# A change to a kernel

A Trainium2 kernel in raw Bass. Each change is traced through the code before it is run; then its result is given, and at the end why.

## The inputs

From the reference program:

~~~python
kernel_name = 'mk_gnn_ffn_d2_gnn_r8_1fa3ff'
~~~

The reference program's inputs, by name, type and shape:

~~~text
x: float32 [3750, 512]
src: int32 [60000]
dst: int32 [60000]
edge_type_8: int32 [60000]
edge_weight: float32 [60000]
L0_gnn_Wfc: float32 [8, 64, 512]
L0_gnn_Wa: float32 [8, 128]
L0_gnn_w1: float32 [256, 512]
L0_gnn_b1: float32 [256]
L0_gnn_w2: float32 [512, 256]
L0_gnn_b2: float32 [512]
L0_gnn_ln_g: float32 [512]
L0_gnn_ln_b: float32 [512]
L0_ffn_gate_weight: float32 [512, 16]
L0_ffn_w1: float32 [16, 512, 512]
L0_ffn_b1: float32 [16, 512]
L0_ffn_w2: float32 [16, 512, 512]
L0_ffn_b2: float32 [16, 512]
L1_gnn_W: float32 [512, 512]
L1_gnn_a_src: float32 [8, 64]
L1_gnn_a_dst: float32 [8, 64]
L1_gnn_et_emb: float32 [8, 8]
L1_gnn_ln_gamma: float32 [512]
L1_gnn_ln_beta: float32 [512]
L1_ffn_Wr: float32 [8, 512]
L1_ffn_br: float32 [8]
L1_ffn_W1: float32 [8, 512, 256]
L1_ffn_b1: float32 [8, 256]
L1_ffn_W2: float32 [8, 256, 512]
L1_ffn_b2: float32 [8, 512]
~~~

## The kernel

This version passes the check below. Parts that the changes do not touch are left out, as marked.

~~~python
from contextlib import ExitStack
import concourse.bass as bass
from concourse import mybir
F32 = mybir.dt.float32
BF16 = mybir.dt.bfloat16
I32 = mybir.dt.int32
ALU = mybir.AluOpType
ACT = mybir.ActivationFunctionType
AX = mybir.AxisListType.X
P = 128
N = 3750
D = 512
KC = D // P
NT = -(-N // P)
NPAD = NT * P
H, DH = 8, 64
E = 60000
CH = 16
GE = 256
J = GE // P
GC = 15
CL = GC * GE
EPAD = CH * CL
NG = EPAD // GE
NGR = -(-E // GE)
SB = 2 * GE
TBLK = 5
HD = D // 2
GS = GC - 2 * TBLK + 1
PB = GC - GS
HELD = GS - 1
SBT = 6
LEAD = 4
DR = 5
PICKS = CH * TBLK
PICKS_BEFORE = (3, 0)
TURNS_AT = ({**{28 + 3 * n: ("d", n) for n in range(10)}, **{58 + 3 * n: ("d", 11 + n) for n in range(4)}, 76: ("d", 10), **{m: ("g", i) for i, m in enumerate((4, 9, 14, 45, 60, 70))}},
            {**{4 + 4 * n: ("d", n) for n in range(10)}, **{44 + 4 * n: ("d", 11 + n) for n in range(4)}, 78: ("d", 10), **{m: ("g", i) for i, m in enumerate((2, 7, 21, 37, 53, 74))}})
OH = 4
HT = NT // 2
STEPS = NGR + NT - 1
OPEN = 4
# ... lines 43 to 48 stand in the diff
WIDE_FROM = 128
WIDE_GROUP = 104
HD = D // 2
GP = NG // 2
WORD = 256
PAD_DST = NPAD - 1
EPS = 1e-5
BIG = 1.0e30
TB = 3
NB = NT // TB
BT = TB * P
DFF0 = 256
E0 = 16
CAP = N // E0 * 2
Q0 = 4
PQ = CAP // Q0
E1, DFF1 = 8, 256
F1 = DFF1 // P
MT = (2 * N + E1 * (P - 1)) // P
NEVER = 9999.0
assert PB == 2 * TBLK - 1 and all(len(a) == GC + GS for a in TURNS_AT) and HT * H <= P and HT * 2 == NT
assert NT % TB == 0 and MT % TB == 0 and NGR < WORD and GP <= P and J == 2 and PQ * Q0 == CAP and NG >= NGR and P * CH * GC * J == EPAD
class Chain:
    def __init__(self, eng, sem):
        self.eng, self.sem, self.base, self.k, self.i, self.per = eng, sem, 0, 0, None, 0
    def enter(self, i, per):
        self.base, self.k, self.i, self.per = self.base + self.k, 0, i, per
    def leave(self, rounds):
        assert self.k == self.per, (self.k, self.per)
        self.base, self.k, self.i = self.base + rounds * self.per, 0, None
    def __call__(self, ins):
        self.k += 1
        ins.then_inc(self.sem, 1)
        if self.i is None:
            self.eng.wait_ge(self.sem, self.base + self.k)
        else:
            self.eng.wait_ge(self.sem, self.i * self.per + (self.base + self.k))
def wait_here(eng, sem, value, passed):
    eng.wait_ge(sem, value)
# ... lines 88 to 92 left out
def setup(k):
    nc = k.nc
    with ExitStack() as ctx:
        sem = lambda n: nc.alloc_semaphore(name="setup_" + n)
# ... lines 97 to 149 left out
def normalise(k, out, t):
    return k.nc.vector.tensor_scalar(out, k.x[:, t, :], k.mv[:, t, 0:1], k.rstd[:, bass.ds(t, 1)], ALU.subtract, ALU.mult)
def front(k, name, layer, I, w_dram, a_src_dram, a_dst_dram):
    nc = k.nc
    slope = 0.01 if layer == 0 else 0.2
    with ExitStack() as ctx:
        sem = lambda n: nc.alloc_semaphore(name=name + n)
# ... lines 157 to 178 left out
        pick_width = lambda b: pick_cols(b).stop - b * SB
        early = sb("early", [P, 2 * S], BF16)
        w = sb("w", [P, KC, D], F32)
        z = sb("z", [P, 2, D], F32)
        hn, a_b = (early[:, n * 2 * 2 * D:(n + 1) * 2 * 2 * D].bitcast(F32).rearrange("p (a d) -> p a d", a=2) for n in range(2))
        late_rows = edge[:, 2, 0:S].bitcast(BF16)
        row_slots = [a.rearrange("p (r n) -> p r n", r=2) for a in (early[:, :], late_rows)]
        onehot = w[:, :, :].rearrange("p c n -> p (c n)").bitcast(BF16).rearrange("p (u a n) -> p u a n", u=OH, a=2)
        masked = z
        hn_t = lambda c, at: (k.alpha[:, at] if c == KC - 1 else edge[:, c, at])
        bounds = edge[:, 0:2, :].rearrange("p a n -> p (a n)").bitcast(BF16).rearrange("p (a n) -> p a n", a=4)
        PREV, NEXT, TO_FIRST, TO_LAST = range(4)
        bn = sb("bn", [P, 2, SBT, 6], F32)
        table = sb("table", [P, 3, NT, H], BF16)
        s_src, s_dst_nodes = sb("s_src", [P, NT, H], F32), sb("s_dst", [P, NT, H], F32)
        room = d[:, KC * D:]
        rest = room[:, 0:NT * H].rearrange("p (t h) -> p t h", h=H)
        by_kind = room[:, NT * H:NT * H + P].rearrange("p (c h) -> p c h", h=H)
        et = room[:, NT * H + P:NT * H + P + H]
        spare = room[:, NT * H + P + H:]
        wa = spare[:, 0:KC * 2 * H].rearrange("p (c n) -> p c n", c=KC)
        incl, std = (spare[:, KC * 2 * H + n * NT:KC * 2 * H + (n + 1) * NT] for n in range(2))
        picked = d[:, (GC - HELD) * GE:]
        g_d = edge[:, 2, S:S + DR * GE].rearrange("p (r j n) -> p r j n", r=DR, j=J)
        cc = sb("cc", [P, 3, 2, CH], F32)
        pen = sb("pen", [P, 3], F32)
        carry = sb("carry", [H, CH + 2], F32)
        carry_sum = sb("carry_sum", [H, CH + 2], F32)
        flags = wide[:, 0:CL].bitcast(BF16).rearrange("p (a n) -> p a n", a=2)
        group_of = w[:, 0:2, 0:STEPS]
        if layer == 0:
            dst_rows = k.columns[0:GP, :, :].rearrange("p n j -> p (n j)")[:, 0:2 * GE].rearrange("p (a n) -> p a n", a=2)
        rows = sb("rows", [H, CH], F32)
        back = sb("back", [P, CH], F32)
        init = sb("init", [P, 1], F32)
        loaded, chain_sem, scan_chain = sem("loaded"), sem("chain"), sem("scan_chain")
        x_padded, x_loaded = sem("x_padded"), [sem(f"x_loaded{b}") for b in range(NT // SBT)]
        lists_loaded, dst_loaded, parts_ready, parts_stored = sem("lists_loaded"), sem("dst_loaded"), sem("parts_ready"), sem("parts_stored")
        filled, table_filled, onehots_made, onehots_used, hist_ready, ranks_ready, first_ready = (
            sem("filled"), sem("table_filled"), sem("onehots_made"), sem("onehots_used"), sem("hist_ready"), sem("ranks_ready"), sem("first_ready"))
        var_ready, std_ready, hn_ready, hn_turned, hn_t_ready = (
            sem("var_ready"), sem("std_ready"), sem("hn_ready"), sem("hn_turned"), sem("hn_t_ready"))
        wa_ready, scored, s_copied, s_stored, scattered, table_ready = (
            sem("wa_ready"), sem("scored"), sem("s_copied"), sem("s_stored"), sem("scattered"), sem("table_ready"))
        z_ready, z_copied, z_stored = sem("z_ready"), sem("z_copied"), [sem(f"z_stored{u}") for u in range(2)]
        gathered = [sem(f"gathered{n}") for n in range(GS * J)]
        turned, turn_copied = sem("turned"), sem("turn_copied")
        d_loaded = [sem(f"d_loaded{r}") for r in range(DR)]
        keys_loaded, tiles_loaded = ([sem(f"{n}_loaded{u}") for u in range(2)] for n in ("keys", "tiles"))
        onehot_ready, selected, mask_done, block_done = sem("onehot_ready"), sem("selected"), sem("mask_done"), sem("block_done")
        wide_loaded, bounds_ready, bounds_stored, bounds_loaded = (
            sem("wide_loaded"), sem("bounds_ready"), sem("bounds_stored"), sem("bounds_loaded"))
        kinds_loaded, kinds_ready, kinds_spread, mod_read = sem("kinds_loaded"), sem("kinds_ready"), sem("kinds_spread"), sem("mod_read")
        to_pe, from_pe, to_act, from_act = sem("to_pe"), sem("from_pe"), sem("to_act"), sem("from_act")
        back_pe, back_out, back_act = sem("back_pe"), sem("back_out"), sem("back_act")
        rows_loaded, columns_ready, columns_made, wide_read, flags_ready, logs_in, logs_out = (
            sem(n) for n in ("rows_loaded", "columns_ready", "columns_made", "wide_read", "flags_ready", "logs_in", "logs_out"))
        SG = 4
        NSG = -(-NT // SG)
        group_tiles = lambda g: range(g * SG, min(NT, (g + 1) * SG))
        s_t = d[0:2 * H, (GC - HELD) * GE:(GC - HELD) * GE + 2 * SG * P].rearrange("s (u n) -> s u n", u=2)
        s_taken, s_turned = sem("s_taken"), sem("s_turned")
        G0 = PB
        block_cols = lambda g: slice(g * GE, (g + 1) * GE)
        picked_at = lambda i, j: slice((i % HELD * J + j) * P, (i % HELD * J + j + 1) * P)
        sums = [k.ps[n] for n in (7, 2, 3, 4, 1)]
        MP = -(-CL // 512)
        piece = lambda m: slice(m * 512, min(CL, (m + 1) * 512))
        turns_at = TURNS_AT[layer]
        turn_order = [turns_at[m] for m in sorted(turns_at)]
        with nc.Block() as block:
            @block.sync
            def _(sp):
                def load_x(b):
                    rows = I["x"] if layer == 0 else k.x_rows
                    last = NT // SBT - 1
                    full = SBT - 1 if layer == 0 and b == last else SBT
                    sp.dma_start(k.x[:, b * SBT:b * SBT + full, :],
                                 rows[b * SBT * P:(b * SBT + full) * P, :].rearrange("(t p) d -> p t d", p=P)).then_inc(x_loaded[b], 16)
                    if layer == 0 and b == last:
                        sp.wait_ge(x_padded, 1)
                        sp.dma_start(k.x[0:N - (NT - 1) * P, NT - 1, :], rows[(NT - 1) * P:N, :]).then_inc(x_loaded[b], 16)
                load_x(0)
                sp.dma_start(w[:, :, :], w_dram.rearrange("(c p) n -> p c n", p=P)).then_inc(loaded, 16)
                sp.dma_start(a_b[:, 0, :], a_src_dram.partition_broadcast(P)).then_inc(loaded, 16)
                sp.dma_start(a_b[:, 1, :], a_dst_dram.partition_broadcast(P)).then_inc(loaded, 16)
                for b in range(1, NT // SBT):
                    load_x(b)
                if layer == 0:
# ... lines 268 to 270 left out
                    sp.dma_start(k.src_chunks[:, :], I["src_chunks"][:, G0 * J * CH:]).then_inc(lists_loaded, 16)
# ... lines 272 to 284 left out
                    sp.dma_start(et[:, :], I["et_by_kind"]).then_inc(kinds_loaded, 16)
                sp.wait_ge(s_copied, 2)
                sp.dma_start(k.src_scores.rearrange("(t p) h -> p t h", p=P), s_src[:, :, :]).then_inc(s_stored, 16)
                keys, tiles = (a.rearrange("(c f) -> c f", c=CH)[:, 0:S] for a in (k.src_key, k.src_tile))
                def load_rows(c):
                    if c >= 2:
                        sp.wait_ge(onehot_ready, (c - 1) * TBLK)
                    sp.dma_start(row_slots[c % 2][:, 0, :], keys[c].partition_broadcast(P)).then_inc(keys_loaded[c % 2], 16)
                    if c >= 2:
                        sp.wait_ge(mask_done, (c - 1) * TBLK)
                    sp.dma_start(row_slots[c % 2][:, 1, :], tiles[c].partition_broadcast(P)).then_inc(tiles_loaded[c % 2], 16)
                if layer == 1:
                    load_rows(0)
                for n in range(NT):
                    if layer == 0 and n == 4:
                        sp.wait_ge(parts_ready, 1)
                        sp.dma_start(k.src_key.rearrange("(p n) -> p n", p=P), split[:, 0, :]).then_inc(parts_stored, 16)
                        sp.dma_start(k.src_tile.rearrange("(p n) -> p n", p=P), split[:, 1, :]).then_inc(parts_stored, 16)
                    if layer == 0 and n == 10:
                        sp.wait_ge(parts_stored, 32)
                        load_rows(0)
                    sp.wait_ge(z_copied, n + 1)
                    sp.dma_start(k.z_rows.rearrange("(t p) d -> t p d", p=P)[n], z[:, n % 2, :]).then_inc(z_stored[n % 2], 16)
                sp.wait_ge(z_ready, NT)
                load_rows(1)
                load_rows(2)
                load_rows(3)
                if layer == 1:
                    sp.dma_start(bounds, k.run_bounds.rearrange("a p n -> p a n")).then_inc(bounds_loaded, 16)
                for c in range(4, CH):
                    load_rows(c)
                if layer == 0:
                    sp.wait_ge(bounds_ready, 4)
                    sp.dma_start(k.run_bounds.rearrange("a p n -> p a n"), bounds).then_inc(bounds_stored, 16)
            @block.gpsimd
            def _(pool):
                def pick(i):
                    if i >= HELD:
                        pool.wait_ge(turned, turn_order.index(("g", i - HELD)) + 1)
# ... lines 324 to 329 stand in the diff
                if layer == 0:
                    nc.gpsimd.memset(k.x[:, NT - 1, :], 0.0).then_inc(x_padded, 1)
                    nc.gpsimd.memset(z[:, :, :], -BIG).then_inc(filled, 1)
                    pool.wait_ge(lists_loaded, 32)
                if layer == 0:
                    pool.wait_ge(s_stored, 16)
                else:
                    pool.wait_ge(s_copied, 2)
                for i in range(PICKS_BEFORE[layer]):
                    pick(i)
                if layer == 0:
# ... lines 341 to 346 stand in the diff
                    pool.wait_ge(s_stored, 16)
                for i in range(PICKS_BEFORE[layer], GS):
                    pick(i)
            @block.vector
            def _(dve):
                v = nc.vector
                chain = Chain(dve, chain_sem)
                def stats(b):
                    dve.wait_ge(x_loaded[b], 32 if layer == 0 and b == NT // SBT - 1 else 16)
                    for j in range(SBT):
                        ins = v.bn_stats(bn[:, b % 2, j, :], k.x[:, b * SBT + j, :])
                    chain(ins)
                    for j in range(SBT):
                        ins = v.bn_aggr(k.mv[:, b * SBT + j, :], bn[:, b % 2, j, :])
                    ins.then_inc(var_ready, 1)
                def norm(b):
                    dve.wait_ge(std_ready, b + 1)
                    chain(v.reciprocal(k.rstd[:, b * SBT:(b + 1) * SBT], std[:, b * SBT:(b + 1) * SBT]))
                    for j in range(SBT):
                        n = b * SBT + j
                        if n >= 2:
                            dve.wait_ge(hn_turned, n - 1)
                        normalise(k, hn[:, n % 2, :], n).then_inc(hn_ready, 1)
                stats(0)
                stats(1)
                norm(0)
                dve.wait_ge(loaded, 48)
                prod = d[:, 0:KC * D].rearrange("p (c n) -> p c n", c=KC)
                for s in range(2):
                    chain(v.tensor_tensor(prod, w[:, :, :], a_b[:, s, :].unsqueeze(1).to_broadcast([P, KC, D]), ALU.mult))
                    ins = v.tensor_reduce(wa[:, :, s * H:(s + 1) * H], prod.rearrange("p c (h d) -> p c h d", h=H), AX, ALU.add)
                    if s == 0:
                        chain(ins)
                ins.then_inc(wa_ready, 1)
                for b in range(1, NT // SBT):
                    if b + 1 < NT // SBT:
                        stats(b + 1)
                    norm(b)
                dve.wait_ge(s_turned, NSG)
                scores = k.ps[5][:, 0:NT * 2 * H].rearrange("p (t s h) -> p t s h", t=NT, s=2)
                v.tensor_copy(s_src[:, :, :], scores[:, :, 0, :]).then_inc(s_copied, 1)
                v.tensor_copy(s_dst_nodes[:, :, :], scores[:, :, 1, :]).then_inc(s_copied, 1)
                dve.wait_ge(s_copied, 2)
# ... lines 390 to 396 left out
                ins.then_inc(table_ready, 1)
# ... lines 398 to 509 left out
            def _(pe):
# ... lines 511 to 517 left out
                def score(g):
# ... lines 519 to 525 left out
                    mm.then_inc(scored, 1)
# ... lines 527 to 539 left out
                def count(b):
                    pe.wait_ge(onehots_made, b + 1)
                    for t in range(TO):
                        mm = nc.tensor.matmul(k.ps[5][:, 0:NT], oh_lo[:, b % 2, t, :], oh_hi[:, b % 2, t, :],
                                              start=(b == 0 and t == 0), stop=(b == NOH - 1 and t == TO - 1))
                    mm.then_inc(onehots_used, 1)
                for n in range(LEAD):
                    turn(n)
                pe.wait_ge(wa_ready, 1)
                for n in range(NT):
                    if n + LEAD < NT:
                        turn(n + LEAD)
                    if n % SG == SG - 1 or n == NT - 1:
                        score(n // SG)
                        if n >= SG:
                            turn_scores(n // SG - 1)
                turn_scores(NSG - 1)
                for n in range(NT):
                    if n >= 2:
                        pe.wait_ge(z_copied, n - 1)
                    for c in range(KC):
                        mm = nc.tensor.matmul(k.ps[3 + n % 2][:, :], hn_t(c, slice(n * P, (n + 1) * P)), w[:, c, :], start=(c == 0), stop=(c == KC - 1))
                    mm.then_inc(z_ready, 1)
                    if layer == 0 and n >= 2:
                        count(n - 2)
                    if layer == 1 and n >= 6 and n % 3 == 0 and n // 3 - 2 < MP:
                        spread_kinds(n // 3 - 2)
                if layer == 0:
                    for b in range(NT - 2, NOH):
                        count(b)
                    pe.wait_ge(hist_ready, 1)
                    nc.tensor.matmul(k.ps[6][:, 0:NT], k.before[:, :], hist, start=True, stop=True)
                    nc.tensor.matmul(k.ps[6][:, P:P + NT], k.ones[:, :], hist, start=True, stop=True).then_inc(ranks_ready, 1)
                    pe.wait_ge(first_ready, 1)
                pe.wait_ge(table_ready, 1)
                pe.wait_ge(z_copied, NT)
                if layer == 1:
                    pe.wait_ge(mod_read, MP)
                parts = table[:, :, :, :].rearrange("p s (a t) h -> p s a (t h)", a=2)
                def turn_block(m):
                    kind, n = turn_order[m]
                    if kind == "g":
                        for j in range(J):
                            pe.wait_ge(gathered[n * J + j], 16 * CH)
                    else:
                        pe.wait_ge(d_loaded[n % DR], (n // DR + 1) * 32)
                    if m >= 1:
                        pe.wait_ge(turn_copied, m)
                    for j in range(J):
                        block_in = picked[:, picked_at(n, j)] if kind == "g" else g_d[:, n % DR, j, :]
                        mm = nc.tensor.transpose(k.ps[0][:, j * P:(j + 1) * P], block_in, k.ident[:, :])
                    mm.then_inc(turned, 1)
                for m in range(PICKS + 1):
                    if m < PICKS:
                        pe.wait_ge(onehot_ready, m + 1)
                        if m >= 2:
                            pe.wait_ge(mask_done, m - 1)
                        wide_b = pick_width(m % TBLK)
                        for part in range(3):
                            for half in range(2):
                                mm = nc.tensor.matmul(k.ps[5 + m % 2][0:HT * H, 0:wide_b], parts[:, part, half, :], onehot[:, m % OH, half, 0:wide_b],
                                                      start=(part == 0 and half == 0), stop=(part == 2 and half == 1))
                        mm.then_inc(selected, 1)
                    if m in turns_at:
                        turn_block(turn_order.index(turns_at[m]))
                    if m >= 1:
                        c, b = (m - 1) // TBLK, (m - 1) % TBLK
                        pe.wait_ge(mask_done, m)
                        at = HT * H - c * H
                        nc.tensor.matmul(sums[b][:, 0:pick_width(b)], k.spread[0:HT * H, at:at + P], masked[0:HT * H, (m - 1) % 2, 0:pick_width(b)],
                                         start=(c == 0), stop=(c == CH - 1)).then_inc(block_done, 1)
                if layer == 0:
                    pe.wait_ge(columns_ready, 1)
                    for j in range(J):
                        out = k.ps[5 + j][:, 0:STEPS]
                        for a in range(2):
                            nc.tensor.matmul(out, dst_rows[:, a, j * P:(j + 1) * P], group_of[0:GP, a, :], start=(a == 0), stop=False)
                        mm = nc.tensor.matmul(out, k.ones[0:1, :], base_row[0:1, :], start=False, stop=True)
                    mm.then_inc(columns_made, 1)
            @block.scalar
            def _(act):
                first = k.first_scores[0:EPAD].rearrange("(c g j p) h -> g j p c h", c=CH, g=GC, j=J)
                def root(b):
                    act.wait_ge(var_ready, b + 1)
                    nc.scalar.activation(std[:, b * SBT:(b + 1) * SBT], k.mv[:, b * SBT:(b + 1) * SBT, 1], ACT.Sqrt, bias=k.eps[:, 0:1]).then_inc(std_ready, 1)
                def load_dst(n):
                    for j in range(J):
                        act.dma_start(g_d[:, n % DR, j, :].rearrange("p (c h) -> p c h", c=CH), first[n, j]).then_inc(d_loaded[n % DR], 16)
                def take_scores(g):
                    w_ = len(group_tiles(g)) * P
                    act.wait_ge(scored, g + 1)
                    if g == 0:
                        act.wait_ge(wa_ready, 1)
                    if g >= 2:
                        act.wait_ge(s_turned, g - 1)
                    nc.scalar.copy(s_t[:, g % 2, 0:w_], k.ps[2 + g % 2][0:2 * H, 0:w_]).then_inc(s_taken, 1)
                root(0)
                root(1)
                for n in range(NT):
                    at = slice(n * P, (n + 1) * P)
                    if n % SBT == 0 and n // SBT + 1 < NT // SBT and n > 0:
                        root(n // SBT + 1)
                    act.wait_ge(hn_turned, n + 1)
                    turned_x = k.ps[n % 2].rearrange("p (c n) -> p c n", c=KC)
                    nc.scalar.copy(edge[:, :, at], turned_x[:, 0:KC - 1, :])
                    nc.scalar.copy(k.alpha[:, at], turned_x[:, KC - 1, :]).then_inc(hn_t_ready, 1)
                    if n >= LEAD and (n - LEAD) % SG == SG - 1:
                        take_scores((n - LEAD) // SG)
                for g in range((NT - LEAD) // SG, NSG):
                    take_scores(g)
                for n in range(NT):
                    act.wait_ge(z_ready, n + 1)
                    if n >= 2:
                        act.wait_ge(z_stored[n % 2], 16 * (n // 2))
                    elif layer == 0:
                        act.wait_ge(table_filled, 16)
                    nc.scalar.copy(z[:, n % 2, :], k.ps[3 + n % 2][:, :]).then_inc(z_copied, 1)
                act.wait_ge(z_ready, NT)
                if layer == 0:
                    act.wait_ge(first_ready, 1)
                else:
                    act.wait_ge(mod_read, MP)
                for m, (kind, n) in enumerate(turn_order):
                    if (kind, n) == ("d", 0):
                        act.wait_ge(scattered, 16 * NT)
                        for r in range(DR):
                            load_dst(r)
                    act.wait_ge(turned, m + 1)
                    out = d[:, block_cols(n)] if kind == "d" else e[:, block_cols(G0 + n)]
                    nc.scalar.copy(out, k.ps[0][:, 0:GE]).then_inc(turn_copied, 1)
                    if kind == "d" and n + DR < GC:
                        load_dst(n + DR)
                for b in range(TBLK):
                    act.wait_ge(block_done, (CH - 1) * TBLK + b + 1)
                    nc.scalar.copy(e[:, pick_cols(b)], sums[b][:, 0:pick_width(b)])
        PIECES = 5
        PW = CL // PIECES
        PT = PW // P
        av = k.alpha[:, :].rearrange("p (c g j h) -> p c g j h", c=CH, g=GC, j=J)
        TURNS = GC * J
        TG = 4
        TGS = -(-TURNS // TG)
        TR = 4
        turns_of = lambda u: range(u * TG, min(TURNS, (u + 1) * TG))
        backwards_of, values_of = (False, False, True, False, True), (0, 0, 1, 2, 1)
        ag = av.rearrange("p c g j h -> p (g j) c h")
        def take_back(copy, u):
            own = turns_of(u)
            return copy(ag[:, own.start:own.stop, :, :], k.ps[2 + u % TR][:, 0:len(own) * P].rearrange("p (n c h) -> p n c h", c=CH, h=H))
        with nc.Block() as block:
            @block.sync
            def _(sp):
                sp.wait_ge(bounds_stored if layer == 0 else bounds_loaded, 16)
            @block.vector
            def _(dve):
                v = nc.vector
                chain = Chain(dve, scan_chain)
                turns = [0]
                def scan(out, vals, backwards):
                    step = -1 if backwards else 1
                    near, far = (NEXT, TO_LAST) if backwards else (PREV, TO_FIRST)
                    chain(v.tensor_tensor_scan(out[:, ::step], bounds[:, near, ::step], vals[:, ::step], -BIG, ALU.add, ALU.max))
                    end = out[:, 0:1] if backwards else out[:, CL - 1:CL]
                    v.tensor_scalar(cc[:, int(backwards), 0, :], k.chunk_sel[:, 1:CH + 1], end, None, ALU.mult).then_inc(to_pe, 1)
                    turns[0] += 1
                    dve.wait_ge(from_pe, turns[0])
                    cv = carry[:, 1:CH + 1]
                    chain(v.tensor_copy(rows[:, :], k.ps[0][0:H, CH:2 * CH]))
# ... lines 708 to 817 left out
def aggregate(k, name, layer):
    nc = k.nc
    with ExitStack() as ctx:
        sem = lambda n: nc.alloc_semaphore(name=name + n)
        sb = lambda n, s, d: ctx.enter_context(nc.sbuf_tensor(name + n, s, d))
        zg = sb("zg", [P, SLOTS, J, D], F32)
# ... lines 824 to 830 left out
        gathered = [[sem(f"gathered{r}_{j}") for j in range(J)] for r in range(SLOTS)]
        lanes = k.banks[:, OPEN + 1, 0:P]
        scales = k.banks[:, 6:8, :].rearrange("p b n -> p (b n)")
        slot = lambda g: (g + 1) % SLOTS
# ... lines 835 to 845 left out
        with nc.Block() as block:
# ... lines 847 to 850 left out
                def begin(t):
                    if layer == 0:
                        nc.scalar.copy(bank(t), k.zero_bf[:, 0:1].to_broadcast([P, D])).then_inc(zeroed, 1)
                    else:
                        nc.scalar.activation(bank(t), k.x[:, t, :], ACT.Identity, bias=shift[:, t:t + 1], scale=k.rstd[:, t:t + 1]).then_inc(zeroed, 1)
                def moments(t):
                    chain(nc.scalar.activation(k.res_shift[:, t:t + 1], total[:, t:t + 1], ACT.Copy, scale=-1.0 / D))
                    chain(nc.scalar.activation(bank(t), k.acc_all[:, t, :], ACT.Square, bias=k.res_shift[:, t:t + 1], accum_out=squares[:, t:t + 1]))
                if layer == 0:
                    act.sem_inc(zeroed, OPEN)
                else:
                    act.wait_ge(shift_ready, 1)
                    act.wait_ge(cleared, 1)
                    for t in range(OPEN):
                        begin(t)
                for t in range(NT):
                    if t < NT - 1:
                        act.wait_ge(summed, act.value_load(k.tile_end[0:1, t:t + 1], min_val=1, max_val=STEPS))
                    else:
                        act.wait_ge(summed, STEPS)
                    sums = dict(accum_out=total[:, t:t + 1]) if layer == 1 else {}
                    nc.scalar.activation(k.acc_all[:, t, :], bank(t), ACT.Copy, **sums).then_inc(evicted, 1)
                    act.wait_ge(evicted, t + 1)
                    if layer == 1:
                        moments(t)
                    if t + OPEN < NT:
                        begin(t + OPEN)
                if layer == 1:
                    nc.scalar.activation(squares, squares, ACT.Sqrt, bias=k.eps[:, 0:1], scale=1.0 / D).then_inc(std_ready, 1)
            @block.gpsimd
            def _(pool):
                for g in range(NGR):
                    r = slot(g)
                    if g >= SLOTS:
                        pool.wait_ge(slot_free, g - SLOTS + 1)
                    for j in range(J):
                        n = g * J + j
                        pool.indirect_dma_start(zg[:, r, j, :], None, k.z_rows[:, :],
                                                bass.IndirectOffsetOnAxis(k.src_groups[:, n:n + 1], 0)).then_inc(gathered[r][j], 16)
# ... lines 890 to 895 stand in the diff
            def _(dve):
                v = nc.vector
                def load_scales(b):
                    g, wide = b * SCALE_BLOCK, min(SCALE_BLOCK, NGR - b * SCALE_BLOCK) * J * H
                    at = g % SCALE_RING * J * H
                    return v.tensor_copy(scales[:, at:at + wide], k.alpha[:, g * J * H:g * J * H + wide]).then_inc(scales_ready, 1)
                def make_onehot(n):
                    if onehot_before(n) >= 0:
                        dve.wait_ge(summed, onehot_before(n) + 1)
                    v.tensor_tensor(onehot_at(n), lanes.unsqueeze(1).to_broadcast([P, J, P]), bcast_last(k.columns[:, n, :], P),
                                    ALU.is_equal).then_inc(onehot_ready, 1)
                if layer == 1:
                    v.scalar_tensor_tensor(shift, k.mv[:, :, 0], -1.0, k.rstd[:, :], ALU.mult, ALU.mult).then_inc(shift_ready, 1)
                v.tensor_copy(lanes, k.iota).then_inc(lanes_copied, 1)
                load_scales(0)
                dve.wait_ge(lanes_copied, 1)
                made = 0
                for g in range(NGR):
                    upto = min(STEPS, g + min(look(g), 3 + 3 * g))
                    for n in range(made, upto):
                        make_onehot(n)
                    made = upto
                    if g % SCALE_BLOCK == 0:
                        dve.wait_ge(scales_ready, g // SCALE_BLOCK + 1)
                    if g % SCALE_BLOCK == SCALE_BLOCK // 2 and g + SCALE_BLOCK // 2 < NGR:
                        load_scales(g // SCALE_BLOCK + 1)
                    for j in range(J):
                        dve.wait_ge(gathered[slot(g)][j], (g // SLOTS + 1) * 16)
                    z = zg[:, slot(g), :, :].rearrange("p j (h d) -> p (j h) d", h=H)
                    at = g % SCALE_RING * J * H
                    v.tensor_tensor(z, z, bcast_last(scales[:, at:at + J * H], DH), ALU.mult).then_inc(msg_ready, 1)
                for n in range(made, STEPS):
                    make_onehot(n)
                if layer == 1:
                    dve.wait_ge(std_ready, 1)
                    v.reciprocal(k.res_rstd, squares).then_inc(inverse_ready, 1)
                    dve.wait_ge(inverse_ready, 1)
                    v.tensor_tensor(k.res_shift[:, :], k.res_shift[:, :], k.res_rstd, ALU.mult)
            @block.tensor
            def _(pe):
# ... lines 936 to 942 left out
                def places(group, tile):
                    return nc.snap(group & (SLOTS - 1), [mybir.EngineType.PE]), nc.snap(tile & (OPEN - 1), [mybir.EngineType.PE])
                group, tile = word(0)
                at, bank = places(group, tile)
                for n in range(STEPS):
# ... lines 948 to 950 left out
                    for j in range(J):
                        mm = nc.tensor.matmul(k.banks[:, bass.ds(bank, 1), :].rearrange("p a n -> p (a n)"), onehot_at(n)[:, j, :],
                                              zg[:, bass.ds(at, 1), j, :].rearrange("p a n -> p (a n)"), start=False, stop=True, skip_group_check=True)
# ... lines 954 to 998 left out
def finish_layer0(k, I):
    nc = k.nc
    name = "fin0_"
    with ExitStack() as ctx:
        sem = lambda n: nc.alloc_semaphore(name=name + n)
# ... lines 1004 to 1027 left out
        y_turned, x_turned, h_ready, h_done, o_ready, o_read, x_ready, xn_ready, scored, x_stored, xn_stored = (
            sem(n) for n in ("y_turned", "x_turned", "h_ready", "h_done", "o_ready", "o_read", "x_ready", "xn_ready", "scored", "x_stored", "xn_stored"))
        with nc.Block() as block:
# ... lines 1031 to 1083 left out
            def _(act):
# ... lines 1085 to 1114 left out
                for n in range(NB):
# ... lines 1116 to 1126 left out
                    if n >= 1:
                        if n >= 2:
                            act.wait_ge(scored, n - 1)
# ... lines 1130 to 1140 left out
                act.wait_ge(scored, NB - 1)
                take(x_turned, NB - 1, x_t, at)
            @block.tensor
            def _(pe):
# ... lines 1145 to 1172 left out
                def logits(n, at):
# ... lines 1174 to 1178 left out
                    mm.then_inc(scored, 1)
# ... lines 1180 to 1205 left out
def finish_layer1(k, I):
    nc = k.nc
    name = "fin1_"
    with ExitStack() as ctx:
        sem = lambda n: nc.alloc_semaphore(name=name + n)
# ... lines 1211 to 1219 left out
        loaded, x_stored, chain_sem, hn_ready, x_ready, xn_ready, x_turned, turn_copied, scored = (
            sem(n) for n in ("loaded", "x_stored", "chain", "hn_ready", "x_ready", "xn_ready", "x_turned",
                             "turn_copied", "scored"))
        moments_ready, std2_ready = sem("moments_ready"), sem("std2_ready")
        std2 = sb("std2", [P, TB], F32)
        with nc.Block() as block:
# ... lines 1226 to 1255 left out
            def _(act):
# ... lines 1257 to 1261 left out
                def take(n):
                    if n > 0:
                        act.wait_ge(scored, n)
# ... lines 1265 to 1285 left out
            def _(pe):
                pe.wait_ge(loaded, 48)
                for n in range(NB):
# ... lines 1289 to 1300 left out
                    mm.then_inc(scored, 1)
def choose_tokens(k, I):
    nc = k.nc
    name = "choose_"
    with ExitStack() as ctx:
        sem = lambda n: nc.alloc_semaphore(name=name + n)
# ... lines 1307 to 1343 left out
        with nc.Block() as block:
# ... lines 1345 to 1353 left out
            def _(dve):
# ... lines 1355 to 1383 left out
                with dve.Fori(0, 15) as b:
                    chain.enter(b, per)
                    bits = step_bits[:, bass.ds(b, 1), :].rearrange("p a d -> p (a d)")
                    low = step_bits[:, bass.ds(b, 1), 0:1].rearrange("p a d -> p (a d)")
# ... lines 1388 to 1466 left out
def experts0(k, I):
# ... lines 1468 to 1471 left out
    with ExitStack() as ctx:
        sem = lambda n: nc.alloc_semaphore(name=name + n)
# ... lines 1474 to 1487 left out
        gathered = [sem(f"gathered{u}") for u in range(U)]
# ... lines 1489 to 1494 left out
        b1_col = lambda e, f: b1[:, :, :].rearrange("p e f -> p (e f)")[:, bass.ds(e * F + f, 1)]
        gate_col = lambda e, q: k.slot_gate[:, :, :].rearrange("p e q -> p (e q)")[:, bass.ds(e * Q0 + q, 1)]
        tokens = k.slot_token[:, :, :].rearrange("p e q -> p (e q)")
        gates = k.slot_gate[:, :, :].rearrange("p e q -> p (e q)")
        with nc.Block() as block:
# ... lines 1500 to 1510 left out
            def _(pool):
                def gather(n, u):
                    wait_here(pool, gather_tok_ready, n + 1, passed)
                    for q in range(Q0):
                        pool.indirect_dma_start(xg[:, u, q, :], None, k.hn_rows[:, :],
                                                bass.IndirectOffsetOnAxis(gather_tok[:, u, q:q + 1], 0)).then_inc(gathered[u], 16)
                def body(i, last):
                    for u in range(U):
# ... lines 1519 to 1522 left out
                        for q in range(Q0):
                            pool.indirect_dma_start(k.x_rows[:, :], bass.IndirectOffsetOnAxis(add_tok[:, u, q:q + 1], 0),
# ... lines 1525 to 1533 left out
            def _(dve):
                v = nc.vector
                chain = Chain(dve, chain_sem)
                def place_list(n, b):
                    at = k.place[:, :, :].rearrange("p e t -> p (e t)")[:, bass.ds(n * NT, NT)]
                    v.tensor_tensor(placed[:, b], bcast_last(at, PQ), k.iota_bf[:, 0:PQ].unsqueeze(1).to_broadcast([P, NT, PQ]),
                                    ALU.is_equal).then_inc(placed_ready, 1)
                def read_list(n, b):
                    dve.wait_ge(list_copied, n + 1)
                    at = bass.ds(n * Q0, Q0)
# ... lines 1544 to 1547 left out
                def body(i, lists, last):
                    for u in range(U):
# ... lines 1550 to 1554 left out
                        v.tensor_copy(add_tok[:, u, :], tokens[:, bass.ds(e * Q0, Q0)]).then_inc(add_tok_ready, 1)
                        dve.wait_ge(w_loaded[u], i * 48 + 48)
                        for q in range(Q0):
                            dve.wait_ge(y_ready, i * (U * Q0) + (u * Q0 + q + 1))
                            if q == 0 and not last:
                                v.tensor_copy(gather_tok[:, u, :], tokens[:, bass.ds(e * Q0 + U * Q0, Q0)]).then_inc(gather_tok_ready, 1)
# ... lines 1561 to 1609 left out
            def _(pe):
                def turn(n, u, i, h_count):
                    pe.wait_ge(gathered[u], i * (16 * Q0) + 16 * Q0)
# ... lines 1613 to 1620 left out
                def sum_list(n, bank, b):
                    pe.wait_ge(placed_ready, n + 1)
                    for t in range(NT):
                        mm = nc.tensor.matmul(k.ps[bank][0:PQ, 0:Q0 * 5], placed[:, b, t, :],
                                              k.by_quarter[:, bass.ds(n, 1), t, :, :].rearrange("p a q f -> p (a q f)"),
# ... lines 1626 to 1666 left out
def route1(k, I):
    nc = k.nc
    name = "route1_"
    with ExitStack() as ctx:
        sem = lambda n: nc.alloc_semaphore(name=name + n)
# ... lines 1672 to 1837 left out
def experts1(k, I):
    nc = k.nc
    name = "exp1_"
    with ExitStack() as ctx:
        sem = lambda n: nc.alloc_semaphore(name=name + n)
# ... lines 1843 to 1851 left out
        turned, x_t_ready, g_ready, h_ready, gelu_done, h_turned, h_t_ready, y_ready, y_done, gate_ready, y_scaled, landed, passed = (
            sem(n) for n in ("turned", "x_t_ready", "g_ready", "h_ready", "gelu_done", "h_turned", "h_t_ready",
                             "y_ready", "y_done", "gate_ready", "y_scaled", "landed", "passed"))
# ... lines 1855 to 1857 left out
        with nc.Block() as block:
            @block.sync
            def _(sp):
                sp.sem_inc(landed, TB)
                with sp.Fori(0, R) as i:
                    for j in range(TB):
                        sp.wait_ge(added[j], i * 16 + 16)
                        sp.sem_inc(landed, 1)
            @block.gpsimd
            def _(pool):
                def gather(n):
                    pool.indirect_dma_start(xin[:, n % TB, :], None, k.routed_rows[:, :],
                                            bass.IndirectOffsetOnAxis(k.slot_tokens[:, n:n + 1], 0)).then_inc(x_loaded[n % TB], 16)
                def scatter(n):
                    wait_here(pool, landed, pool.value_load(k.scatter_after[0:1, n:n + 1], min_val=TB, max_val=MT + TB), passed)
                    pool.wait_ge(y_scaled, TB + n + 1)
                    pool.indirect_dma_start(k.out[:, :], bass.IndirectOffsetOnAxis(k.slot_rows[:, n:n + 1], 0),
# ... lines 1875 to 1884 left out
            def _(dve):
# ... lines 1886 to 1892 left out
                def body(i, last):
                    expert = [dve.value_load(k.tile_expert[0:1, bass.ds(i * TB + j, 1)], min_val=0, max_val=E1 - 1) for j in range(TB)]
                    for j in range(TB):
                        dve.wait_ge(g_ready, i * TB + (j + 1 + TB))
                        v.tensor_tensor(h[:, j, :], k.ps[3 + j][:, 0:DFF1], b1[:, bass.ds(expert[j], 1), :].rearrange("p a n -> p (a n)"),
# ... lines 1898 to 1902 left out
                    for j in range(TB):
                        ins = v.tensor_copy(gate[:, j:j + 1], gates[:, j, bass.ds(expert[j], 1)])
# ... lines 1905 to 1908 left out
                    for j in range(TB):
                        dve.wait_ge(y_ready, i * TB + (j + 1))
                        dve.wait_ge(landed, i * TB + (j + 1))
                        v.tensor_tensor(y[:, j, :], k.ps[3 + j][:, :], b2[:, bass.ds(expert[j], 1), :].rearrange("p a n -> p (a n)"),
# ... lines 1913 to 1930 left out
            def _(pe):
# ... lines 1932 to 1938 left out
                def body(i, last):
                    expert = [pe.value_load(k.tile_expert[0:1, bass.ds(i * TB + j, 1)], min_val=0, max_val=E1 - 1) for j in range(TB)]
                    for j in range(TB):
                        pe.wait_ge(x_t_ready, i * TB + (j + 1 + TB))
                        pe.wait_ge(y_done, i * TB + (j + 1))
                        for c in range(KC):
                            mm = nc.tensor.matmul(k.ps[3 + j][:, 0:DFF1], x_t[:, j, c, :], w1[:, bass.ds(expert[j], 1), c, :].rearrange("p a n -> p (a n)"),
# ... lines 1946 to 1954 left out
                    for j in range(TB):
                        pe.wait_ge(h_t_ready, i * TB + (j + 1))
                        for f in range(F1):
                            mm = nc.tensor.matmul(k.ps[3 + j][:, :], h_t[:, j, f, :], w2[:, bass.ds(expert[j], 1), f, :].rearrange("p a n -> p (a n)"),
# ... lines 1959 to 1979 left out
def build(nc, I, out):
    k = Core()
    k.nc = nc
    with ExitStack() as ctx:
# ... lines 1984 to 2000 left out
        k.before = sb("before", [P, P], F32)
# ... lines 2002 to 2023 left out
        k.src_chunks = sb("src_chunks", [P, GS * J * CH], I32)
# ... lines 2025 to 2051 left out
def kernel(**inputs):
# ... lines 2053 to 2061 left out
    arrays = {
        "x": a["x"],
        "src_groups": by_group(src), "src_chunks": by_chunk(src), "dst_groups": by_group(dst),
# ... lines 2065 to 2082 left out
    I = {n: nc.dram_tensor("in_" + n, v.shape, mb.dt.from_np(v.dtype), kind="ExternalInput").ap() for n, v in arrays.items()}
# ... lines 2084 to 2087 left out
~~~

## The check

Each version is built for the chip and then run in the instruction-level simulator with its race detector on. The run must end, and the outputs must be finite and agree with the reference within bounds. A version can fail by a data race, a semaphore race, a deadlock, NaN or inf, wrong values, a read of memory that it has not written, or a refusal by the build. The simulator fills memory that was never written with NaN and refuses most reads of bytes that still belong to an earlier tile.

## Change 1, to the kernel above

~~~diff
--- before.py
+++ after.py
@@ -43,6 +43,8 @@
 SCALE_BLOCK = 16
 SCALE_RING = 64
 SLOTS = 8
+UNDER_WAY = 2
+SCORES_UNDER_WAY = 4
 LOOK = NT - SLOTS
 RING = LOOK + 5
 WIDE = RING + 7
@@ -324,6 +326,9 @@
                     for j in range(J):
                         for c in range(CH):
                             n = (i * J + j) * CH + c
+                            if n >= SCORES_UNDER_WAY:
+                                landed = n - SCORES_UNDER_WAY
+                                pool.wait_ge(gathered[landed // CH], (landed % CH + 1) * 16)
                             at = picked_at(i, j).start + c * H
                             pool.indirect_dma_start(picked[:, at:at + H], None, k.src_scores[:, :],
                                                     bass.IndirectOffsetOnAxis(k.src_chunks[:, n:n + 1], 0)).then_inc(gathered[i * J + j], 16)
@@ -341,6 +346,8 @@
                     pool.wait_ge(first_ready, 1)
                     pool.wait_ge(table_filled, 16)
                 for n in range(NT):
+                    if n >= SCORES_UNDER_WAY:
+                        pool.wait_ge(scattered, (n - SCORES_UNDER_WAY + 1) * 16)
                     pool.indirect_dma_start(k.first_scores[:, :], bass.IndirectOffsetOnAxis(k.first_edge[:, n:n + 1], 0),
                                             s_dst_nodes[:, n, :], None).then_inc(scattered, 16)
                 if layer == 1:
@@ -890,6 +897,8 @@
             @block.sync
             def _(sp):
                 for n in range(NGR - SLOTS):
+                    landed = n + SLOTS - UNDER_WAY
+                    sp.wait_ge(gathered[slot(landed)][0], (landed // SLOTS + 1) * 16)
                     sp.wait_ge(summed, sp.value_load(k.group_freed[0:1, n:n + 1], min_val=1, max_val=STEPS))
                     sp.sem_inc(slot_free, 1)
             @block.vector
~~~

### Trace

1. The diff, hunk by hunk.
   - Hunk 1 adds the constants `UNDER_WAY = 2` and `SCORES_UNDER_WAY = 4`.
   - Hunk 2, in `pick` of `front`, adds a pool wait on `gathered[landed // CH]` before each score gather into `picked`.
   - Hunk 3 adds a pool wait on `scattered` before each scatter into `k.first_scores`.
   - Hunk 4, in `aggregate`, adds a sync wait on `gathered[slot(landed)][0]` before the `summed` wait and the `slot_free` increment.
   - No buffer, bank, shape or operand changes.

2. Names and indices. In `front`, `gathered` has GS*J entries. GS = 15 - 10 + 1 = 6 and J = 2, so there are 12. With CH = 16, n runs 0 to 191. The largest landed is 187, giving 187 // 16 = 11, which is in range. `landed` is a local of `pick`. In `aggregate` it is a local of the sync function, whose `slot` and `gathered` are defined above it. The names are sound.

3. Hunk 4: can the sync engine and pool block each other?
   - Sync trip n = 0: landed = 6, slot(6) = 7, value 16. Pool issues groups 0 to 7 without any `slot_free`, so group 6 lands.
   - Trip 1: landed = 7, slot 0, value (0 + 1) * 16 = 16. Group 7 is the first user of slot 0, so the count agrees.
   - Trip 2: landed = 8, slot 1, value 32. Pool issues group 8 after `slot_free` >= 1, which trip 0 gives.
   - In general trip n needs group n + 6, which needs `slot_free` >= n - 1, while n trips are already done.
   - NGR = ceil(60000 / 256) = 235, so the last trip is n = 226: landed = 232, slot 1, value 480. Group 232 needs `slot_free` >= 225, and 226 have been given. No cycle arises.

4. Hunk 4: can two gathers fill one count? Each `gathered[r][j]` takes one DMA per use of its slot. Group landed + 8 reuses the slot only after `slot_free` >= landed + 1 = n + 7, which lies beyond trip n. Only one DMA is therefore in flight on that semaphore at the wait, and its full 16 can have one meaning. Waiting on j = 0 alone weakens only the throttle, because the vector engine still waits on both halves before it reads `zg`.

5. Hunk 2: does progress hold? Pool waits for its own earlier gathers. At n = 4 it waits for gather 0, already issued. At i = HELD = 5 pool first waits for `turned`, which depends on picks already issued in full; their DMAs finish without further pool work. The new wait for n = 160 names landed = 156, `gathered[9]` >= 13 * 16 = 208, also already issued. No deadlock comes from these lines.

6. Hunk 2: what can meet each count?
   - At n = 0 to 3 there is no wait, so gathers 0, 1, 2 and 3 are issued, each with `.then_inc(gathered[i * J + j], 16)` on `gathered[0]`.
   - At n = 4 pool waits for `gathered[0]` >= 16. All four gathers may be in flight, and their increments can total 64.
   - The Trainium skill's DMA page states that every engine used posts its own +1, that engines finish independently, and that two DMAs in flight on one semaphore let a partial count pass before the earlier DMA has landed. It asks for one semaphore per in-flight slot. It also says that sharing a queue does not order the completions.
   - So 16 may come from gather 0, or from parts of gathers 0 to 3. Is any line ordering gather 1's increments behind that wait? Nothing printed stands between them.

7. The middle and end of that loop. At n = 10, the wait is `gathered[0]` >= 7 * 16 = 112, with gathers 7, 8 and 9 adding to the same semaphore. At n = 19, landed = 15 and the value is 256, the full sum of all 16 gathers, so that one is unambiguous. Twelve of every sixteen landed values are ambiguous in this way, plus the next ones until the tile's last gather has been issued. The former wait, `pe.wait_ge(gathered[n * J + j], 16 * CH)`, used only the total.

8. Hunk 3 has the same form. At n = 4 pool waits for `scattered` >= 16 with scatters 0 to 3 in flight on that one semaphore; at n = 29 for 26 * 16 = 416 with 26 to 28 outstanding. The scalar engine's `16 * NT` = 480 is still a total.

9. Does this spoil data? No consumer relies on the partial waits: PE reads `picked` after 256 and the scalar engine loads `first` after 480. Values would stay right. The fault lies in the waits themselves, which different increments can satisfy. Elsewhere the printed code splits such semaphores, as with `x_loaded[b]`, `z_stored[n % 2]` and `keys_loaded[c % 2]`.

10. Weighing up. Hunk 4 holds, and neither deadlock nor changed values follows. The partial waits on `gathered` and `scattered` share a semaphore among DMAs in flight, from the fifth gather or scatter on. The forecast is a semaphore race report; the remaining doubt is whether the detector treats DMAs of one pool queue as ordered.

Verdict before the run: it fails with a semaphore race (chance of passing: 22 in 100).

### Result

The version failed with a semaphore race.

~~~text
SemaphoreRace: Pool (I-304) waits for semaphore $135 front0_gathered0 >= 16, which can be met by Pool (I-292) (incremented it to 16) and also by Pool (I-301) (incremented it to 64): on hardware the wait may pass after either.
~~~

## Trying a fix

Steps 6 and 7 found this fault. I-304 is the pool's wait before gather 4; I-292 and I-301 are likely gathers 0 and 3, taking `front0_gathered0` to 16 and 64. Step 8 gives its twin on `scattered`. Each wait must count everything issued on its semaphore.

~~~diff
--- before.py
+++ after.py
@@ -327,6 +327,6 @@
                         for c in range(CH):
                             n = (i * J + j) * CH + c
-                            if n >= SCORES_UNDER_WAY:
-                                landed = n - SCORES_UNDER_WAY
+                            if n >= SCORES_UNDER_WAY and n % SCORES_UNDER_WAY == 0:
+                                landed = n - 1
                                 pool.wait_ge(gathered[landed // CH], (landed % CH + 1) * 16)
                             at = picked_at(i, j).start + c * H
@@ -347,6 +347,6 @@
                     pool.wait_ge(table_filled, 16)
                 for n in range(NT):
-                    if n >= SCORES_UNDER_WAY:
-                        pool.wait_ge(scattered, (n - SCORES_UNDER_WAY + 1) * 16)
+                    if n >= SCORES_UNDER_WAY and n % SCORES_UNDER_WAY == 0:
+                        pool.wait_ge(scattered, n * 16)
                     pool.indirect_dma_start(k.first_scores[:, :], bass.IndirectOffsetOnAxis(k.first_edge[:, n:n + 1], 0),
                                             s_dst_nodes[:, n, :], None).then_inc(scattered, 16)
~~~

Pool now waits only at multiples of 4, for the full sum issued: 64, 128, 192 and 256 per `gathered` entry, since 4 divides `CH`, and 64 to 448 on `scattered`. Later increments are issued after the wait, so none can stand in. At most four gathers, and four scatters, stay in flight. All awaited DMAs are already issued, so no deadlock arises. The remaining risk is a fault in `aggregate` that the first report hid. Chance of passing: 90 in 100.

The patched version passed the check.

The pass confirms the new waits on `gathered` and `scattered` together, in the simulator; the patched version was not run on a chip. It cures the fault and keeps at most four of each in flight, but gives up the rolling window: all four must land before the next. "64, 128, 192 and 256 per `gathered` entry" is false for `gathered[11]`, where no Pool wait for 256 follows. "Must count everything" is too strong: an uncounted increment ordered after the counted ones is safe.

## Why change 1 failed

The rule comes from the message, and the Trainium skill's DMA page agrees: engines finish independently, so a wait for part of a count may pass on another DMA's increments. The first passing kernel shared the increments too, but its `pe.wait_ge(gathered[n * J + j], 16 * CH)` asked only for the full sum.

In the printed code only the checker objects: an early pass merely loosens the throttle, which the first kernel lacked, while PE and the scalar engine wait for full totals.

The trace in hindsight. The verdict before the run was right, and step 6 decided it. Step 7 is false in "Twelve of every sixteen landed values are ambiguous": at landed % CH = 12, 13 or 14, gather 15 of that semaphore is already issued, so in a block whose waits all occur 15 of 16 are ambiguous and only the last, 256, is not. Step 8's second fault, the partial waits on `scattered`, is gone from the patched version, which waits there for the sum of all scatters issued; no run reported that fault by itself. The closing doubt, whether the detector treats DMAs of one pool queue as ordered, is settled for the increments of these gathers on one semaphore: it does not. The patched version leaves the sync waits of step 4 unchanged and passes, which supports that step in the simulator.

To carry over. When a change throttles DMAs by waiting for a partial count, look for increments of that semaphore which the wait does not count and which are ordered neither after the wait nor after the counted increments; if there are any, wait at intervals for the sum of all DMAs issued, or use one semaphore per in-flight slot.
